# A change to a kernel

A Trainium2 kernel in raw Bass for eight cores. Each change is traced through the code before it is run; then its result is given, and at the end why.

## The inputs

From the reference program:

~~~python
kernel_name = 'mk_prb_d1_jaxref_2048_6394d0'
~~~

The reference program's inputs, by name, type and shape, before any split over the cores:

~~~text
L0_attn_x: float32 [8, 2048, 2048]
L0_attn_Wq: float32 [2048, 2048]
L0_attn_Wk: float32 [2048, 2048]
L0_attn_Wv: float32 [2048, 2048]
L0_attn_Wo: float32 [2048, 2048]
L0_ffn_ln1_w: float32 [2048]
L0_ffn_ln2_w: float32 [2048]
L0_ffn_Wq: float32 [2048, 2048]
L0_ffn_Wk: float32 [2048, 2048]
L0_ffn_Wv: float32 [2048, 2048]
L0_ffn_Wo: float32 [2048, 2048]
L0_ffn_A: float32 [2048, 16]
L0_ffn_B: float32 [16, 8192]
L0_ffn_W_in_base: float32 [8192, 2048]
L0_ffn_W_up_base: float32 [8192, 2048]
L0_ffn_W_down: float32 [2048, 8192]
~~~

## The kernel

This version passes the check below. Parts that the changes do not touch are left out, as marked.

~~~python
import numpy as np
import ml_dtypes
from contextlib import ExitStack
import concourse.bass as bass
import concourse.mybir as mybir
from concourse.bass_utils import run_bass_kernel_spmd
F32 = mybir.dt.float32
BF16 = mybir.dt.bfloat16
U8 = mybir.dt.uint8
AF = mybir.ActivationFunctionType
ALU = mybir.AluOpType
AX = mybir.AxisListType
D = 2048
NT = 2048
H = 16
HD = 128
FF = 8192
NJ = D // 128
NTB = NT // 512
NFC = FF // 128
RSQ_HD = float(1.0 / np.sqrt(HD))
KB = 1024
# ... lines 23 to 27 left out
def host_prep(inputs):
    f = np.float32
    g = {}
    def t_of(key):
        return np.ascontiguousarray(np.asarray(inputs[key], f).T)
    for nm, key in [("wq1t", "L0_attn_Wq"), ("wk1t", "L0_attn_Wk"), ("wo1t", "L0_attn_Wo"),
                    ("wq2t", "L0_ffn_Wq"), ("wk2t", "L0_ffn_Wk"),
                    ("wint", "L0_ffn_W_in_base"), ("wupt", "L0_ffn_W_up_base"),
                    ("wdnt", "L0_ffn_W_down")]:
        g[nm] = _tile_lhsT(t_of(key))
    g["wv1t"] = _tile_lhsT(t_of("L0_attn_Wv"), bm=256)
    g["wo2t"] = _tile_lhsT(np.asarray(inputs["L0_ffn_Wo"], f))
    g["wv2t"] = np.ascontiguousarray(np.asarray(inputs["L0_ffn_Wv"], f).reshape(H, 128, D))
    A = np.asarray(inputs["L0_ffn_A"], f)
    g["a_t"] = np.ascontiguousarray(A.reshape(NJ, 128, 16).transpose(1, 0, 2).reshape(128, NJ * 16))
    b4 = np.zeros((4, 32, FF), f)
    b4[:, 0:16, :] = np.asarray(inputs["L0_ffn_B"], f)
    g["b_t"] = b4.reshape(128, FF)
    g["ln1t"] = np.ascontiguousarray(np.asarray(inputs["L0_ffn_ln1_w"], f).reshape(NJ, 128).T)
    g["ln2t"] = np.ascontiguousarray(np.asarray(inputs["L0_ffn_ln2_w"], f).reshape(NJ, 128).T)
    half = HD // 2
    theta = 10000.0 ** (-np.arange(half, dtype=np.float64) * 2.0 / HD)
    ang = np.arange(NT, dtype=np.float64)[None, :] * theta[:, None]
    g["ropec"] = np.ascontiguousarray(np.concatenate([np.cos(ang), np.cos(ang)], axis=0).astype(f))
# ... lines 52 to 60 stand in the diff
        self.seen = {}
    def wait_ge(self, sem, value):
        if self.seen.get(sem.name, 0) < value:
            self.e.wait_ge(sem, value)
            self.seen[sem.name] = value
def col0(qb, t):
    return max(0, t - 4 * qb) * 128
class Plan:
# ... lines 69 to 71 left out
        self.bank, self.prev, self.user = {}, {}, {}
        self.pj, self.rope, self.vev, self.fold, self.xt = {}, {}, {}, {}, {}
        self.ev2, self.nm = {}, {}
        self.ring, self.at = [5, 6, 7], 0
# ... lines 76 to 95 left out
    def load(self, slot, after=None):
# ... lines 97 to 104 left out
    def take(self, key, bank=None):
        if bank is None:
            bank = self.ring[self.at % len(self.ring)]
            self.at += 1
        self.bank[key] = bank
        self.prev[key] = self.user.get(bank)
        self.user[bank] = key
    def group(self, key):
# ... lines 113 to 115 left out
        for kinds, table in ((("q", "k"), self.rope), (("v",), self.vev), (("woa", "wva"), self.fold),
                             (("wo1",), self.xt), (("q2", "k2"), self.ev2)):
            if kind in kinds:
                table[key] = len(table) + 1
    def first_attention(self):
# ... lines 121 to 130 stand in the diff
            self.load(self.slot[w], key)
        self.steps1 = [([], [], []) for _ in range(self.nt + LAG)]
# ... lines 133 to 167 left out
        self.ring, self.at = list(range(8)), 0
        for ic in range(16):
            for tb in range(1 if ic < 3 else 0, NTB):
                self.group(("wo1", ic, tb))
            self.load(self.slot["wo1", ic], ("wo1", ic, 3))
        for pr in range(8):
            self.take(("vp", pr))
# ... lines 175 to 182 stand in the diff
            out += [(("v", h, pr), j, 0.5) for pr in range(8) for j in range(2 * NJ)]
        return out
    def length(self, key):
        return 2 * NJ if key[0] == "v" else NJ
# ... lines 187 to 259 left out
def ffn_jobs():
    for hf in range(2):
        for ch in range(2):
            for p in range(16):
                yield "gate", hf, ch, p
                yield "up", hf, ch, p
            for ic in range(16):
                yield "down", hf, ch, ic
JOBS = list(ffn_jobs())
PAIR_JOBS = [n for n, job in enumerate(JOBS) if job[0] != "down"]
# ... lines 270 to 283 stand in the diff
    "fw0 fw1 fw2 fs fp sn fv sg gu dn ob ob0 ob1 ob2 ob3 ob4 ob5"
).split()
def build():
    nc = bass.Bass("TRN2", target_bir_lowering=False)
    din = {}
# ... lines 289 to 294 stand in the diff
        ("wo1t", [16, 128, 2048]), ("wq2t", [16, 128, 2048]), ("wk2t", [16, 128, 2048]),
        ("wo2t", [16, 128, 2048]), ("wv2t", [16, 128, 2048]),
        ("wint", [NFC, 128, 2048]), ("wupt", [NFC, 128, 2048]), ("wdnt", [16, 128, 8192]),
        ("a_t", [128, 256]), ("b_t", [128, FF]), ("ln1t", [128, NJ]), ("ln2t", [128, NJ]),
        ("ropec", [128, NT]), ("ropes", [128, NT]),
# ... lines 300 to 305 stand in the diff
    base_sp = nc.dram_tensor("base_sp", [NJ, NTB, 128, 512], F32, kind="Internal").ap()
    th_sp = nc.dram_tensor("th_sp", [16, 1024], F32, kind="Internal").ap()
# ... lines 308 to 313 left out
    plan = Plan()
    tiles, NTL = plan.tiles, plan.nt
    with ExitStack() as ctx:
        NW = 6
        O_XN, O_AO, O_W = 0, 64 * KB, 128 * KB
        O_C = O_W + NW * 4 * KB
        O_A = O_C + 2 * KB
        O_B = O_A + 32 * KB
        TOTAL = O_B + 21 * KB
        start = (nc.sbuf_base + 31) // 32 * 32
        ctx.enter_context(nc.sbuf_tensor("arena", [128, TOTAL], U8))
        def at(name, cols, dt, off, rows=128):
            return nc.alloc_sbuf_tensor_at(name, [rows, cols], dt, offset=start + off)
        XN = [at(f"xn{j}", 2048, BF16, O_XN + j * 4 * KB) for j in range(NJ)]
        AO = [at(f"ao{j}", 2048, BF16, O_AO + j * 4 * KB) for j in range(H)]
        W = [at(f"w{j}", 2048, BF16, O_W + j * 4 * KB) for j in range(NW)]
        c = O_C
        TRI = at("tri", 128, BF16, c)
        ONES = at("ones", 128, BF16, c + 256)
# ... lines 333 to 337 left out
        NEGB = at("negb", H, F32, c + 1920)
        ROPEC = at("ropec_s", 2048, F32, O_A)
        ROPES = at("ropes_s", 2048, F32, O_A + 8 * KB)
        T1 = [at(f"tr{i}", 512, F32, O_A + (16 + 2 * i) * KB) for i in range(2)]
        V = [at(f"v{i}", 2048, BF16, O_A + (20 + 4 * i) * KB) for i in range(3)]
        K1 = [at(f"k{i}", 2048, BF16, O_B + 4 * i * KB) for i in range(2)]
# ... lines 344 to 355 stand in the diff
        WVA = at("wva", 4096, BF16, O_W + 16 * KB)
        AREP = at("arep", 2048, F32, O_A + 24 * KB)
        XT = [at(f"xt{i}", 512, F32, O_B + 2 * i * KB) for i in range(4)]
        RX = [at(f"rx{i}", 512, F32, O_A + (16 + 2 * i) * KB) for i in range(2)]
# ... lines 360 to 386 left out
        ps = [ctx.enter_context(nc.psum_tensor(f"ps{i}", [128, 512], F32)) for i in range(8)]
        S = {n: ctx.enter_context(nc.semaphore(f"s_{n}")) for n in SEMS}
# ... lines 389 to 396 left out
        def blk(tb):
            return slice(tb * 512, (tb + 1) * 512)
        def arm_no(h, qb):
            return 2 * (4 * h + qb)
# ... lines 401 to 408 stand in the diff
        base_at, count_n = {}, [0, 0, 0, 0]
        n_early = n_late = 0
        for key in plan.xt:
# ... lines 412 to 432 left out
        def _(e):
            pe = Once(e)
            def bank_free(key):
                old = plan.prev[key]
# ... lines 437 to 444 stand in the diff
                    pe.wait_ge(S["vev"], 2 * plan.vev[old])
                elif k in ("woa", "wva"):
                    pe.wait_ge(S["fold"], plan.fold[old])
                elif k == "wo1":
                    pe.wait_ge(S["xt"], plan.xt[old])
                elif k == "qk":
                    pe.wait_ge(S["sq"], old[1] + 1)
                elif k == "dn":
                    pe.wait_ge(S["arm"], arm_no(old[1], old[2]) + 1)
                elif k == "sv":
                    pe.wait_ge(S["arm"], arm_no(old[1], old[2]) + 2)
                elif k == "vp":
                    pe.wait_ge(S["vpe"], 2 * old[1] + 2)
                elif k in ("q2", "k2"):
                    pe.wait_ge(S["ev2"], plan.ev2[old])
                elif k == "nm":
                    pe.wait_ge(S["nr"], plan.nm[old])
                elif k == "qk2":
                    pe.wait_ge(S["ex"], old[1] + 1)
                elif k == "sv2":
                    pe.wait_ge(S["mod"], mod_no(old[1], old[2]))
# ... lines 466 to 483 stand in the diff
                    bank_free(key)
# ... lines 485 to 491 stand in the diff
                    h, pr = key[1], key[2]
# ... lines 493 to 499 stand in the diff
                    w = weight(("wo2", key[1]))
                    pe.wait_ge(S["at"], 16)
                    m = e.matmul(ps[b][:, 0:16], w[:, j * 128:(j + 1) * 128], AT[:, j * 16:(j + 1) * 16],
                                 start=j == 0, stop=j == NJ - 1)
                elif kind == "wva":
                    h = key[1]
                    w = weight(("wv2", h))
                    pe.wait_ge(S["fold"], plan.fold["woa", h])
                    m = e.matmul(ps[b][:, j * 16:(j + 1) * 16], w[:, j * 128:(j + 1) * 128],
                                 WOA[:, h * 16:(h + 1) * 16], start=True, stop=True)
                else:
                    ic, tb = key[1], key[2]
                    w = weight(("wo1", ic))
                    pe.wait_ge(S["arm"], arm_no(j, tb) + 2)
                    m = e.matmul(ps[b][:], w[:, j * 128:(j + 1) * 128], AO[j][:, blk(tb)],
                                 start=j == 0, stop=j == H - 1)
                if j == plan.length(key) - 1:
                    m.then_inc(S["pj"], 1)
            def poly_qk(i):
                h, qb, t = tiles[i]
                o = col0(qb, t)
                pe.wait_ge(S["rope"], 3 * max(plan.rope["k", h, t // 4], plan.rope["q", h, qb]))
# ... lines 522 to 524 left out
            def poly_sv(i):
                h, qb, t = tiles[i]
                o = col0(qb, t)
                sv, first, last = plan.bank["sv", h, qb], t == 0, t == 4 * qb + 3
# ... lines 529 to 536 left out
                if first:
                    bank_free(("sv", h, qb))
                e.matmul(ps[sv][:, o:512], V[h % 3][:, t * 128:(t + 1) * 128], s4[:, o:512], start=first, stop=last)
# ... lines 540 to 552 stand in the diff
                if i < NTL:
                    poly_qk(i)
                for key, j in mid:
                    proj(key, j)
# ... lines 557 to 564 left out
            for pr in range(8):
                b = plan.bank["vp", pr]
                bank_free(("vp", pr))
                pe.wait_ge(S["fold"], plan.fold["wva", H - 1])
                for u in range(2):
                    k = 2 * pr + u
                    for jc in range(NJ):
                        pe.wait_ge(S["h1"], jc + 1)
# ... lines 573 to 575 left out
            def proj2(key, j):
# ... lines 577 to 581 left out
                if key[0] == "nm":
                    n = plan.nm[key]
                    pe.wait_ge(S["qsq"], n)
                    e.matmul(ps[b][:], ONES[:], QSQ[(n - 1) % 2][:], start=True, stop=True).then_inc(S["nm"], 1)
# ... lines 586 to 600 left out
            def soft_sv(i):
                h, qb, t = tiles[i]
                o = col0(qb, t)
                sv, first, last = plan.bank["sv2", h, qb], t == 0, t == 4 * qb + 3
# ... lines 605 to 715 left out
                else:
                    pair(n, job)
# ... lines 718 to 743 stand in the diff
                act.wait_ge(S["pj"], plan.pj[key])
                for h in (h0, h0 + 1):
                    if h >= 3:
                        act.wait_ge(S["sv"], plan.last_tile(h - 3) + 1)
                    dst = V[h % 3][:, pr * 256:(pr + 1) * 256].rearrange("p (u c) -> p u c", u=2)
                    e.activation(out=dst, in_=src[:, :, (h - h0) * 128:(h - h0 + 1) * 128],
                                 func=AF.Copy).then_inc(S["vev"], 1)
            def ends(units):
                for key, j in units:
                    if key[0] == "v" and j == 2 * NJ - 1:
                        v_copy(key)
# ... lines 755 to 766 stand in the diff
            def poly_pow(i):
                h, qb, t = tiles[i]
# ... lines 769 to 771 left out
                e.activation(out=S4[i % 5][:, o:512], in_=Z[i % 3][:, o:512], func=AF.Square).then_inc(S["pwa"], 1)
            def poly_rec(h, qb):
                n = arm_no(h, qb)
                act.wait_ge(S["arm"], n + 1)
# ... lines 776 to 789 stand in the diff
                    poly_sq(i)
# ... lines 791 to 800 left out
            for pr in range(8):
                act.wait_ge(S["vp"], pr + 1)
                for u in range(2):
                    e.activation(out=vpv[:, 2 * pr + u, :, 0:16],
                                 in_=ps[plan.bank["vp", pr]][:, u * 256:(u + 1) * 256].rearrange(
                                     "p (h c) -> p h c", h=H), func=AF.Copy).then_inc(S["vpe"], 1)
            def norm_end(h):
                act.wait_ge(S["nfd"], 4 * h + 3)
                e.activation(out=NMX[:, 0:1], in_=NMX[:, 0:1], func=AF.Ln).then_inc(S["nfa"], 1)
                act.wait_ge(S["nfa"], 2 * h + 1)
                e.activation(out=NMX[:, 0:1], in_=NMX[:, 0:1], func=AF.Exp, scale=0.5).then_inc(S["nfa"], 1)
# ... lines 812 to 815 left out
            def soft_exp(i):
# ... lines 817 to 824 left out
                e.activation(out=PT[i % 5][:, o:512], in_=ps[QKB2[i % 3]][:, o:512], func=AF.Exp, scale=RSQ_HD,
                             bias=NEGB[:, h:h + 1]).then_inc(S["ex"], 1)
# ... lines 827 to 848 left out
            act.wait_ge(S["mod"], mod_no(H - 1, 3))
            e.activation(out=MOD[0:16, :], in_=MOD[0:16, :], func=AF.Tanh).then_inc(S["th"], 1)
            def snap(k, which, bank):
                act.wait_ge(S["fp"], 7 * k + "431".index(which) + 1)
                e.activation(out=SN[k % 2][which][:], in_=ps[bank][:], func=AF.Copy).then_inc(S["sn"], 1)
            def silu(dst, src):
                e.activation(out=dst, in_=src, func=AF.Silu).then_inc(S["sg"], 1)
# ... lines 856 to 881 left out
        def _(e):
# ... lines 883 to 922 stand in the diff
                p, t1 = ps[plan.bank[key]], T1[(n - 1) % 2]
                dst = qtile(h) if which == "q" else K1[h % 2]
                dve.wait_ge(S["pj"], plan.pj[key])
                dve.wait_ge(S["rc"], 16)
                dve.wait_ge(S["rs"], 16)
                e.tensor_tensor(out=t1[0:64, :], in0=p[64:128, :], in1=ROPES[64:128, blk(tb)], op=ALU.mult)
                e.tensor_tensor(out=t1[64:128, :], in0=p[0:64, :], in1=ROPES[0:64, blk(tb)],
                                op=ALU.mult).then_inc(S["rope"], 1)
                dve.wait_ge(S["rope"], 3 * n - 2)
                e.tensor_tensor(out=p[:], in0=p[:], in1=ROPEC[:, blk(tb)], op=ALU.mult).then_inc(S["rope"], 1)
# ... lines 933 to 938 stand in the diff
                dve.wait_ge(S["pj"], plan.pj[key])
# ... lines 940 to 945 left out
            def wo1_out(key):
# ... lines 947 to 952 left out
                e.tensor_tensor(out=XT[n][:], in0=ps[plan.bank[key]][:], in1=MREP[:, blk(tb)],
                                op=ALU.subtract).then_inc(S["xt"], 1)
# ... lines 955 to 963 left out
            def poly_pow(i):
# ... lines 965 to 968 left out
                e.tensor_tensor(out=S4[i % 5][:, o:512], in0=Z[i % 3][:, o:512], in1=Z[i % 3][:, o:512],
                                op=ALU.mult).then_inc(S["pwd"], 1)
            def poly_out(h, qb, i):
# ... lines 972 to 974 left out
                e.tensor_scalar_max(out=ARM[:], in0=ps[4][:], scalar1=1e-6).then_inc(S["arm"], 1)
# ... lines 976 to 989 stand in the diff
                    dve.wait_ge(S["p2"], 16)
# ... lines 991 to 999 left out
            for ic in range(16):
# ... lines 1001 to 1003 left out
                dve.wait_ge(S["ln1"], 16)
# ... lines 1005 to 1007 left out
                e.scalar_tensor_tensor(out=XN[ic][:], in0=XN[ic][:], scalar=LN1[:, ic:ic + 1], in1=RSHREP[:],
                                       op0=ALU.mult, op1=ALU.mult).then_inc(S["h1"], 1)
            dve.wait_ge(S["pj"], plan.pj["wo1", 15, 3])
            e.memset(vp32[:, 0:4096], ONES_PAIR).then_inc(S["vpm"], 1)
            def q2_out(key):
                which, h, tb = key
# ... lines 1014 to 1018 left out
                e.tensor_copy(out=dst[h % 2][:, blk(tb)], in_=ps[plan.bank[key]][:]).then_inc(S["ev2"], 1)
            def norm_max(key):
                h, col = key[1], key[2]
                dve.wait_ge(S["nm"], plan.nm[key])
                dve.wait_ge(S["nfd"], 4 * h)
                e.reduce_max(out=NMX[:, col:col + 1], in_=ps[plan.bank[key]][:], axis=AX.X).then_inc(S["nr"], 1)
            def norm_end(h):
# ... lines 1026 to 1030 left out
                e.tensor_tensor(out=NMX[:, 0:1], in0=NMX[:, 0:1], in1=NMX[:, 4:5],
                                op=ALU.mult).then_inc(S["nfd"], 1)
# ... lines 1033 to 1151 left out
            def blocks(n, job):
# ... lines 1153 to 1168 left out
                else:
# ... lines 1170 to 1172 left out
                    e.tensor_tensor(out=g0[:, blk(1)], in0=SG["12"][:], in1=b["12"][:],
                                    op=ALU.mult).then_inc(S["gu"], 1)
                    e.tensor_tensor(out=g1[:, blk(0)], in0=SG["21"][:], in1=b["21"][:],
                                    op=ALU.mult).then_inc(S["gu"], 1)
# ... lines 1177 to 1181 left out
                if kind == "up":
                    dve.wait_ge(S["fv"], f + 4)
                    e.tensor_tensor(out=g0[:, blk(0)], in0=SG["11"][:], in1=sn["4"][:],
                                    op=ALU.mult).then_inc(S["gu"], 1)
# ... lines 1186 to 1188 left out
                if kind == "up":
                    dve.wait_ge(S["fv"], f + 6)
                    e.tensor_tensor(out=g1[:, blk(1)], in0=SG["22"][:], in1=sn["3"][:],
                                    op=ALU.mult).then_inc(S["gu"], 1)
# ... lines 1193 to 1215 left out
        def _(e):
            gp = Once(e)
            def wload(name):
# ... lines 1219 to 1236 stand in the diff
                    wload(name)
            def ends(units):
                for key, j in units:
                    if j == plan.length(key) - 1:
                        freed(key)
            def poly_mask(i):
# ... lines 1243 to 1245 left out
                gp.wait_ge(S["tri"], 16)
                if i % 2 == 0:
                    gp.wait_ge(S["pwa"], i // 2 + 1)
                else:
# ... lines 1250 to 1259 stand in the diff
                if 1 <= i <= NTL:
                    h, qb, t = tiles[i - 1]
# ... lines 1262 to 1267 left out
            gp.wait_ge(S["pj"], plan.pj["wo1", 15, 3])
            e.memset(vp32[:, 4096:8192], ONES_PAIR).then_inc(S["vpz"], 1)
            e.memset(vp32[:, 8192:8256], ONES_PAIR).then_inc(S["vpz"], 1)
            for name in plan.frees["vp", 7]:
                gp.wait_ge(S["vp"], 8)
                wload(name)
            n_sq = 0
            def square(key):
                which, h, tb = key
                src = (Q2 if which == "q2" else K2)[h % 2][:, blk(tb)]
                n = plan.ev2[key]
                for k in range(4):
                    gp.wait_ge(S[f"xd{k}"], count_n[k])
                gp.wait_ge(S["ev2"], n)
                gp.wait_ge(S["nm"], n - 2)
                e.tensor_tensor(out=QSQ[(n - 1) % 2][:], in0=src, in1=src, op=ALU.mult).then_inc(S["qsq"], 1)
            def ends2(units):
                for key, j in units:
                    if key[0] in ("q2", "k2") and j == NJ - 1:
                        square(key)
                        for name in plan.frees.get(key, []):
                            gp.wait_ge(S["pj2"], plan.ev2[key])
                            wload(name)
            def soft_mask(i):
# ... lines 1292 to 1294 left out
                gp.wait_ge(S["ex"], i + 1)
                e.tensor_tensor(out=pt[:, o:o + 128], in0=pt[:, o:o + 128], in1=TRI[:],
                                op=ALU.mult).then_inc(S["msk2"], 1)
            def load_first():
                gp.wait_ge(S["pj2"], ALL2)
                for n in range(NR):
                    for u in range(2):
                        src = din["wint" if JOBS[n][0] == "gate" else "wupt"][2 * JOBS[n][3] + u]
                        e.dma_start(out=R[n][:, u * 2048:(u + 1) * 2048], in_=src).then_inc(S[f"fw{n}"], 16)
# ... lines 1304 to 1314 left out
            def load_b(g):
                if g >= 2:
                    gp.wait_ge(S["fp"], 7 * (4 * (g - 2) + 3))
                gp.wait_ge(S[f"bb{g % 2}"], 16 * (g // 2))
                hg = g % 16
                e.dma_start(out=BB[g % 2][:], in_=din["b_t"][:, hg * 512:(hg + 1) * 512]).then_inc(S[f"bb{g % 2}"], 16)
            def load_job(n):
                kind, hf, ch, p = JOBS[n]
                slot = S[f"fw{n % NR}"]
                if n >= NR:
                    if JOBS[n - NR][0] == "down":
                        gp.wait_ge(S["dn"], 2 * DOWN_NO[n - NR] + 2)
                    else:
                        gp.wait_ge(S["fp"], 7 * (PAIR_NO[n - NR] + 1))
                    gp.wait_ge(slot, raw_done(n) - 32)
                for u in range(2):
                    if kind == "down":
                        src = din["wdnt"][p][:, (2 * ch + u) * 2048:(2 * ch + u + 1) * 2048]
                    else:
                        src = din["wint" if kind == "gate" else "wupt"][32 * ch + 2 * p + u]
                    e.dma_start(out=R[n % NR][:, u * 2048:(u + 1) * 2048], in_=src).then_inc(slot, 16)
            gp.wait_ge(S["mod"], mod_no(H - 1, 3))
            gp.wait_ge(S["sv2"], NTL)
# ... lines 1338 to 1345 left out
                    if g < 32:
                        load_b(g)
# ... lines 1348 to 1394 stand in the diff
                e.dma_start(out=AREP[:], in_=rows_sp[0].partition_broadcast(128)).then_inc(S["p2"], 16)
            def base_out(key):
                n, done = base_at[key]
                sp.wait_ge(S["xt"], plan.xt[key])
# ... lines 1399 to 1409 left out
            def residual_load(n):
# ... lines 1411 to 1414 left out
                e.dma_start(out=RX[r][:], in_=xT[ic * 128:(ic + 1) * 128, blk(tb)]).then_inc(S[f"rx{r}"], 16)
# ... lines 1416 to 1423 left out
            def h2_rows(hf):
# ... lines 1425 to 1430 left out
                for i in range(2):
                    sp.wait_ge(S[f"rh{i}"], 16 * hf)
                    e.dma_start(out=RSH[hf][i][:], in_=rows_sp[2, blk(2 * hf + i)].partition_broadcast(128)).then_inc(
                        S[f"rh{i}"], 16)
            def load_piece(kind, j, hf, dst, sem, before):
                jc = j if kind in ("b11", "b12") else 8 + j
# ... lines 1437 to 1492 left out
            for m in range(128):
                if m == 64:
                    for i in range(2):
# ... lines 1496 to 1498 left out
                        e.dma_start(out=THL[0:16, :], in_=th_sp[:, blk(i)]).then_inc(S["thl"], 16)
# ... lines 1500 to 1512 left out
                            n_second += 1
            for r in range(6):
# ... lines 1515 to 1526 stand in the diff
    return np.stack(outs)
~~~

## The check

Each version is built for the chip and then run in the instruction-level simulator with its race detector on. The run must end, and the outputs must be finite and agree with the reference within bounds. A version can fail by a data race, a semaphore race, a deadlock, NaN or inf, wrong values, a read of memory that it has not written, or a refusal by the build. The simulator fills memory that was never written with NaN and refuses most reads of bytes that still belong to an earlier tile.

## Change 1, to the kernel above

~~~diff
--- before.py
+++ after.py
@@ -52,9 +52,10 @@
     g["ropes"] = np.ascontiguousarray(np.concatenate([np.sin(ang), -np.sin(ang)], axis=0).astype(f))
     i = np.arange(128)
     g["trim"] = (i[:, None] <= i[None, :]).astype(f).astype(ml_dtypes.bfloat16)
+    g["ident"] = np.eye(128, dtype=f).astype(ml_dtypes.bfloat16)
     x = np.asarray(inputs["L0_attn_x"], f)
-    xts = [np.ascontiguousarray(x[c].T) for c in range(x.shape[0])]
-    return g, xts
+    xs = [(np.ascontiguousarray(x[c]), np.ascontiguousarray(x[c].T)) for c in range(x.shape[0])]
+    return g, xs
 class Once:
     def __init__(self, e):
         self.e = e
@@ -121,10 +122,11 @@
         self.frees = {}
         for s in range(4):
             self.load(s)
-        for tb in range(NTB):
-            self.take(("stat1", tb), (0, 2)[tb % 2])
-            self.take(("stat2", tb), (1, 3)[tb % 2])
-            for key in self.first_keys(tb):
+        for what, key in LN_ORDER:
+            if what == "turn":
+                for u in range(2):
+                    self.take(("turn", key, u), 2 * (key % 2) + u)
+            elif what == "first":
                 self.group(key)
         for w, key in ((("q1", 0), ("q", 0, 3)), (("k1", 0), ("k", 0, 3)),
                        (("v1", 0, 0), ("v", 0, 7)), (("v1", 0, 1), ("v", 0, 7))):
@@ -175,8 +177,6 @@
         self.load(4, ("vp", 7))
         self.load(5, ("vp", 7))
     rows_step = 40 * (H - 1) + 4 + 3
-    def first_keys(self, tb):
-        return [("q", 0, tb), ("k", 0, tb), ("v", 0, 2 * tb), ("v", 0, 2 * tb + 1)]
     def fill_first(self, h):
         out = [((w, h, tb), j, 1.0) for w in "qk" for tb in range(NTB) for j in range(NJ)]
         if h % 2 == 0:
@@ -270,14 +270,28 @@
 PAIR_NO = {n: k for k, n in enumerate(PAIR_JOBS)}
 DOWN_NO = {n: k for k, n in enumerate(n for n, job in enumerate(JOBS) if job[0] == "down")}
 NR = 3
-LN_ORDER = [("stats", 0), ("row", 0), ("stats", 1), ("norm", 0), ("load", 2), ("row", 1), ("first", 0),
-            ("stats", 2), ("norm", 1), ("load", 3), ("row", 2), ("first", 1), ("stats", 3), ("norm", 2),
-            ("row", 3), ("first", 2), ("norm", 3), ("first", 3)]
+def layernorm_order():
+    for t in range(NT // 128):
+        yield "norm", t
+        if t:
+            yield from turned(t - 1)
+    yield from turned(NT // 128 - 1)
+def turned(t):
+    yield "turn", t
+    if t % 2 == 0 and t:
+        yield "first", ("v", 0, t // 2 - 1)
+    if t % 4 == 0 and t:
+        yield "first", ("q", 0, t // 4 - 1)
+    if t % 4 == 1 and t > 1:
+        yield "first", ("k", 0, t // 4 - 1)
+    if t == NT // 128 - 1:
+        yield from [("first", ("v", 0, 7)), ("first", ("q", 0, 3)), ("first", ("k", 0, 3))]
+LN_ORDER = list(layernorm_order())
 LAG = 3
 QKB2 = (0, 1, 4)
 SEMS = (
-    "tri ln1 ln2 rc rs at const x00 x01 x02 x03 x10 x11 x12 x13 w0 w1 w2 w3 w4 w5 "
-    "xb xs stat row rowa r0 r1 r2 nx xn xo0 xo1 xo2 xo3 "
+    "tri idn ln1 ln2 rc rs at const x0 x1 x2 x3 x4 x5 w0 w1 w2 w3 w4 w5 "
+    "bn bnv std nrm turn rows rowa r0 r1 r2 xn xo0 xo1 xo2 xo3 "
     "pj rope vev fold qk sq pwa pwd msk sv arm rec p0 p1 p2 arep xt xd0 xd1 xd2 xd3 h1 "
     "vpm vpz vp vpe pj2 ev2 qsq nm nr nfd nfa qk2 ex msk2 sv2 rec2 mod rx0 rx1 rb0 rb1 res "
     "rh0 rh1 xi0 xi1 xp0 xp1 xp2 xp3 xp4 xp5 xp6 xp7 h2 m2z bb0 bb1 th ths thl lin m2 "
@@ -289,6 +303,7 @@
     def dram_in(name, shape, dt=F32):
         din[name] = nc.dram_tensor(name, list(shape), dt, kind="ExternalInput").ap()
         return din[name]
+    xN = dram_in("xn", [NT, D])
     xT = dram_in("xt", [D, NT])
     for n, shape in [
         ("wq1t", [16, 128, 2048]), ("wk1t", [16, 128, 2048]), ("wv1t", [8, 128, 4096]),
@@ -300,6 +315,7 @@
     ]:
         dram_in(n, shape)
     dram_in("trim", [128, 128], BF16)
+    dram_in("ident", [128, 128], BF16)
     outT = nc.dram_tensor("outt", [D, NT], F32, kind="ExternalOutput").ap()
     xn_sp = nc.dram_tensor("xn_sp", [NJ, 128, NT], BF16, kind="Internal").ap()
     rows_sp = nc.dram_tensor("rows_sp", [3, NT], F32, kind="Internal").ap()
@@ -344,12 +360,19 @@
         S4 = [at(f"sa{i}", 512, BF16, O_B + (8 + i) * KB) for i in range(5)]
         Z = [at(f"z{i}", 512, F32, O_B + (13 + 2 * i) * KB) for i in range(3)]
         ARM = at("arm", 512, F32, O_B + 19 * KB)
-        XF = [[at(f"xf{p}{g}", 2048, F32, O_AO + (32 * p + 8 * g) * KB) for g in range(4)] for p in range(2)]
-        RSM = [(at("rsa", 512, F32, O_A + 28 * KB), at("mra", 512, F32, O_A + 30 * KB)),
-               (at("rsb", 512, F32, O_B + 4 * KB), at("mrb", 512, F32, O_B + 6 * KB))]
-        XB = [at(f"xb{i}", 512, BF16, O_B + (13 + i) * KB) for i in range(4)]
-        XS = [at(f"xs{i}", 512, BF16, O_B + (8 + i) * KB) for i in range(4)]
-        TV = [at("tva", 512, F32, O_B + 17 * KB), at("tvb", 512, F32, O_B + 19 * KB)]
+        XF = [at(f"xf{i}", 2048, F32, O_AO + 8 * i * KB) for i in range(6)]
+        XM = [at(f"xm{i}", 2048, BF16, O_AO + (48 + 4 * i) * KB) for i in range(3)]
+        c = O_AO + 60 * KB
+        IDENT = at("ident_s", 128, BF16, c)
+        BNS = [at(f"bns{i}", 24, F32, c + 256 + 96 * i) for i in range(2)]
+        MV = at("mv", 32, F32, c + 448)
+        VE = at("ve", 16, F32, c + 576)
+        NM = at("nm", 16, F32, c + 640)
+        RS = at("rs16", 16, F32, c + 704)
+        NB = at("nb16", 16, F32, c + 768)
+        MR = at("mr16", 16, F32, c + 832)
+        RSH16 = at("rsh16", 16, F32, c + 896)
+        XNALL = at("xnall", 16 * 2048, BF16, O_XN)
         Q0 = at("q0", 2048, BF16, O_W + 5 * 4 * KB)
         RSHREP = at("rshrep", 2048, F32, O_A)
         MREP = at("mrep", 2048, F32, O_A + 8 * KB)
@@ -401,8 +424,10 @@
         def mod_no(h, qb):
             n = 4 * h + qb
             return n + 1 if h == 0 else 4 + 2 * (n - 4) + 2
-        def x_done(tb):
-            return 16 * (tb // 2 + 1)
+        NTT = NT // 128
+        def x_done(t):
+            return 16 * (t // 6 + 1)
+        xnv = XNALL[:].rearrange("p (j t) -> p j t", j=NJ)
         def res_store(ic, tb):
             n = 4 * ic + tb
             return S[f"rb{n % 2}"], 16 * (2 * (n // 2) + 2)
@@ -437,8 +462,8 @@
                 if old is None:
                     return
                 k = old[0]
-                if k in ("stat1", "stat2"):
-                    pe.wait_ge(S["row"], 8 * old[1] + 3)
+                if k == "turn":
+                    pe.wait_ge(S["xn"], 2 * old[1] + old[2] + 1)
                 elif k in ("q", "k"):
                     pe.wait_ge(S["rope"], 3 * plan.rope[old])
                 elif k == "v":
@@ -466,18 +491,16 @@
             def weight(name):
                 pe.wait_ge(S[f"w{plan.slot[name]}"], plan.wval[name])
                 return W[plan.slot[name]]
-            def stats(tb):
-                s1, s2 = plan.bank["stat1", tb], plan.bank["stat2", tb]
-                pe.wait_ge(S["const"], 1)
-                bank_free(("stat1", tb))
-                bank_free(("stat2", tb))
-                for jc in range(NJ):
-                    n = tb * NJ + jc
-                    pe.wait_ge(S["xb"], n + 1)
-                    e.matmul(ps[s1][:], ONES[:], XB[jc % 4][:], start=jc == 0, stop=jc == NJ - 1)
-                    pe.wait_ge(S["xs"], n + 1)
-                    e.matmul(ps[s2][:], ONES[:], XS[jc % 4][:], start=jc == 0,
-                             stop=jc == NJ - 1).then_inc(S["stat"], 1)
+            def turn(t):
+                pe.wait_ge(S["idn"], 16)
+                pe.wait_ge(S["nrm"], t + 1)
+                for u in range(2):
+                    bank_free(("turn", t, u))
+                    p = ps[plan.bank["turn", t, u]][:].bitcast(BF16)
+                    for j in range(8):
+                        m = e.transpose(p[:, j * 128:(j + 1) * 128],
+                                        XM[t % 3][:, (8 * u + j) * 128:(8 * u + j + 1) * 128], IDENT[:])
+                    m.then_inc(S["turn"], 1)
             def proj(key, j):
                 kind, b = key[0], plan.bank[key]
                 if j == 0:
@@ -485,7 +508,7 @@
                 if kind in ("q", "k"):
                     w = weight(plan.weight_of(key))
                     tb = key[2]
-                    pe.wait_ge(S["xn"], tb * NJ + 4 * (j // 4) + 4)
+                    pe.wait_ge(S["xn"], 2 * (4 * tb + 3) + j // 8 + 1)
                     m = e.matmul(ps[b][:], w[:, j * 128:(j + 1) * 128], XN[j][:, blk(tb)],
                                  start=j == 0, stop=j == NJ - 1)
                 elif kind == "v":
@@ -493,7 +516,7 @@
                     u, jc = j // NJ, j % NJ
                     t = 2 * pr + u
                     w = weight(("v1", h // 2, jc // 8))
-                    pe.wait_ge(S["xn"], t // 4 * NJ + 4 * (jc // 4) + 4)
+                    pe.wait_ge(S["xn"], 2 * t + jc // 8 + 1)
                     m = e.matmul(ps[b][:, u * 256:(u + 1) * 256], XN[jc][:, t * 128:(t + 1) * 128],
                                  w[:, (jc % 8) * 256:(jc % 8 + 1) * 256], start=jc == 0, stop=jc == NJ - 1)
                 elif kind == "woa":
@@ -540,13 +563,12 @@
                 if first:
                     bank_free(("dn", h, qb))
                 e.matmul(ps[4][:, o:512], ONES[:], s4[:, o:512], start=first, stop=last).then_inc(S["sv"], 1)
-            for what, tb in LN_ORDER:
-                if what == "stats":
-                    stats(tb)
+            for what, key in LN_ORDER:
+                if what == "turn":
+                    turn(key)
                 elif what == "first":
-                    for key in plan.first_keys(tb):
-                        for j in range(plan.length(key)):
-                            proj(key, j)
+                    for j in range(plan.length(key)):
+                        proj(key, j)
             for i, (pre, mid, post) in enumerate(plan.steps1):
                 for key, j in pre:
                     proj(key, j)
@@ -718,26 +740,30 @@
         @block.scalar
         def _(e):
             act = Once(e)
-            e.dma_start(out=ROPEC[:], in_=din["ropec"]).then_inc(S["rc"], 16)
-            e.dma_start(out=ROPES[:], in_=din["ropes"]).then_inc(S["rs"], 16)
-            def stats(tb):
-                for jc in range(NJ):
-                    n, g, r = tb * NJ + jc, jc // 4, jc % 4
-                    src = XF[tb % 2][g][:, r * 512:(r + 1) * 512]
-                    act.wait_ge(S[f"x{tb % 2}{g}"], x_done(tb))
-                    act.wait_ge(S["stat"], n - 3)
-                    e.activation(out=XB[r][:], in_=src, func=AF.Copy).then_inc(S["xb"], 1)
-                    e.activation(out=XS[r][:], in_=src, func=AF.Square).then_inc(S["xs"], 1)
-            def row(tb):
-                rs, tv = RSM[tb % 2][0], TV[tb % 2]
-                act.wait_ge(S["row"], 8 * tb + 4)
-                e.activation(out=rs[:], in_=rs[:], func=AF.Ln).then_inc(S["rowa"], 1)
-                act.wait_ge(S["rowa"], 4 * tb + 1)
-                e.activation(out=rs[:], in_=rs[:], func=AF.Exp, scale=-0.5).then_inc(S["rowa"], 1)
-                act.wait_ge(S["row"], 8 * tb + 8)
-                e.activation(out=tv[:], in_=tv[:], func=AF.Ln).then_inc(S["rowa"], 1)
-                act.wait_ge(S["rowa"], 4 * tb + 3)
-                e.activation(out=tv[:], in_=tv[:], func=AF.Exp, scale=-0.5).then_inc(S["rowa"], 1)
+            def norm(t):
+                rs = RS[:, t:t + 1]
+                act.wait_ge(S["bnv"], 2 * t + 2)
+                e.activation(out=rs, in_=VE[:, t:t + 1], func=AF.Ln).then_inc(S["std"], 1)
+                act.wait_ge(S["std"], 3 * t + 1)
+                e.activation(out=rs, in_=rs, func=AF.Exp, scale=-0.5).then_inc(S["std"], 1)
+                act.wait_ge(S["std"], 3 * t + 2)
+                e.activation(out=NB[:, t:t + 1], in_=NM[:, t:t + 1], func=AF.Copy, scale=rs).then_inc(S["std"], 1)
+                act.wait_ge(S["std"], 3 * t + 3)
+                act.wait_ge(S[f"x{t % 6}"], x_done(t))
+                act.wait_ge(S["turn"], 2 * (t - 2))
+                e.activation(out=XM[t % 3][:], in_=XF[t % 6][:], func=AF.Identity, scale=rs,
+                             bias=NB[:, t:t + 1]).then_inc(S["nrm"], 1)
+            def turned_copy(t):
+                for u in range(2):
+                    act.wait_ge(S["turn"], 2 * t + u + 1)
+                    p = ps[plan.bank["turn", t, u]][:].bitcast(BF16)
+                    e.activation(out=xnv[:, 8 * u:8 * u + 8, t * 128:(t + 1) * 128],
+                                 in_=p.rearrange("p (j t) -> p j t", j=8), func=AF.Copy).then_inc(S["xn"], 1)
+            def second_std():
+                act.wait_ge(S["rows"], 4)
+                e.activation(out=RSH16[:], in_=RSH16[:], func=AF.Ln).then_inc(S["rowa"], 1)
+                act.wait_ge(S["rowa"], 1)
+                e.activation(out=RSH16[:], in_=RSH16[:], func=AF.Exp, scale=-0.5).then_inc(S["rowa"], 1)
             def v_copy(key):
                 h0, pr = key[1], key[2]
                 src = ps[plan.bank[key]][:].rearrange("p (u c) -> p u c", u=2)
@@ -755,12 +781,9 @@
             def poly_sq(i):
                 h, qb, t = tiles[i]
                 o = col0(qb, t)
-                if i < 3:
-                    for r in range(3):
-                        act.wait_ge(S[f"r{r}"], 64)
-                elif (i - 3) % 2 == 0:
+                if i >= 3 and (i - 3) % 2 == 0:
                     act.wait_ge(S["pwa"], (i - 3) // 2 + 1)
-                else:
+                elif i >= 3:
                     act.wait_ge(S["pwd"], (i - 3) // 2 + 1)
                 act.wait_ge(S["qk"], i + 1)
                 e.activation(out=Z[i % 3][:, o:512], in_=ps[i % 2][:, o:512], func=AF.Square).then_inc(S["sq"], 1)
@@ -776,14 +799,14 @@
                 e.activation(out=ARM[:], in_=ARM[:], func=AF.Ln).then_inc(S["rec"], 1)
                 act.wait_ge(S["rec"], n + 1)
                 e.activation(out=ARM[:], in_=ARM[:], func=AF.Exp, scale=-1.0).then_inc(S["rec"], 1)
-            for what, tb in LN_ORDER:
-                if what == "stats":
-                    stats(tb)
-                elif what == "row":
-                    row(tb)
-                elif what == "first":
-                    for pr in (2 * tb, 2 * tb + 1):
-                        v_copy(("v", 0, pr))
+            for what, key in LN_ORDER:
+                if what == "norm":
+                    norm(key)
+                elif what == "turn":
+                    turned_copy(key)
+                elif key[0] == "v":
+                    v_copy(key)
+            second_std()
             for i, (pre, mid, post) in enumerate(plan.steps1):
                 ends(pre)
                 if i < NTL:
@@ -883,40 +906,25 @@
             dve = Once(e)
             e.memset(ONES[:], 1.0).then_inc(S["const"], 1)
             e.memset(AT[:], 0.0).then_inc(S["const"], 1)
-            def row(tb):
-                rs, mr = RSM[tb % 2]
-                tv = TV[tb % 2]
-                s1, s2 = plan.bank["stat1", tb], plan.bank["stat2", tb]
-                n = 8 * tb
-                dve.wait_ge(S["stat"], NJ * (tb + 1))
-                if tb >= 2:
-                    for r in range(3):
-                        dve.wait_ge(S[f"r{r}"], 16 * (tb - 1))
-                    dve.wait_ge(S["xn"], NJ * (tb - 1))
-                e.tensor_scalar_mul(out=mr[:], in0=ps[s1][:], scalar1=1.0 / D).then_inc(S["row"], 1)
-                dve.wait_ge(S["row"], n + 1)
-                e.tensor_tensor(out=tv[:], in0=mr[:], in1=mr[:], op=ALU.mult).then_inc(S["row"], 1)
-                dve.wait_ge(S["row"], n + 2)
-                e.scalar_tensor_tensor(out=tv[:], in0=ps[s2][:], scalar=1.0 / D, in1=tv[:], op0=ALU.mult,
-                                       op1=ALU.subtract).then_inc(S["row"], 1)
-                dve.wait_ge(S["row"], n + 3)
-                e.tensor_scalar_add(out=rs[:], in0=tv[:], scalar1=1e-5).then_inc(S["row"], 1)
-                dve.wait_ge(S["rowa"], 4 * tb + 2)
-                e.tensor_tensor(out=mr[:], in0=mr[:], in1=rs[:], op=ALU.mult).then_inc(S["row"], 1)
-                e.tensor_tensor(out=tv[:], in0=tv[:], in1=rs[:], op=ALU.mult).then_inc(S["row"], 1)
-                dve.wait_ge(S["row"], n + 6)
-                e.tensor_tensor(out=tv[:], in0=tv[:], in1=rs[:], op=ALU.mult).then_inc(S["row"], 1)
-                dve.wait_ge(S["row"], n + 7)
-                e.tensor_scalar_add(out=tv[:], in0=tv[:], scalar1=1e-6).then_inc(S["row"], 1)
-            def norm(tb):
-                rs = RSM[tb % 2][0]
-                dve.wait_ge(S["rowa"], 4 * tb + 2)
-                dve.wait_ge(S["stat"], NJ * (tb + 1))
-                for jc in range(NJ):
-                    g, r = jc // 4, jc % 4
-                    src = XF[tb % 2][g][:, r * 512:(r + 1) * 512]
-                    dve.wait_ge(S[f"x{tb % 2}{g}"], x_done(tb))
-                    e.tensor_tensor(out=src, in0=src, in1=rs[:], op=ALU.mult).then_inc(S["nx"], 1)
+            def stats(t):
+                x, bns = XF[t % 6], BNS[t % 2]
+                dve.wait_ge(S[f"x{t % 6}"], x_done(t))
+                for q in range(4):
+                    e.bn_stats(out=bns[:, 6 * q:6 * q + 6], in_=x[:, q * 512:(q + 1) * 512]).then_inc(S["bn"], 1)
+                dve.wait_ge(S["bn"], 5 * t + 4)
+                e.bn_aggr(out=MV[:, 2 * t:2 * t + 2], in_=bns[:]).then_inc(S["bn"], 1)
+                dve.wait_ge(S["bn"], 5 * t + 5)
+                e.tensor_scalar_add(out=VE[:, t:t + 1], in0=MV[:, 2 * t + 1:2 * t + 2], scalar1=1e-5).then_inc(S["bnv"], 1)
+                e.tensor_scalar_mul(out=NM[:, t:t + 1], in0=MV[:, 2 * t:2 * t + 1], scalar1=-1.0).then_inc(S["bnv"], 1)
+            def rows():
+                dve.wait_ge(S["std"], 3 * NTT)
+                e.tensor_scalar_mul(out=MR[:], in0=NB[:], scalar1=-1.0).then_inc(S["rows"], 1)
+                e.tensor_tensor(out=RSH16[:], in0=MV[:].rearrange("p (t c) -> p t c", c=2)[:, :, 1], in1=RS[:],
+                                op=ALU.mult).then_inc(S["rows"], 1)
+                dve.wait_ge(S["rows"], 2)
+                e.tensor_tensor(out=RSH16[:], in0=RSH16[:], in1=RS[:], op=ALU.mult).then_inc(S["rows"], 1)
+                dve.wait_ge(S["rows"], 3)
+                e.tensor_scalar_add(out=RSH16[:], in0=RSH16[:], scalar1=1e-6).then_inc(S["rows"], 1)
             def rope(key):
                 which, h, tb = key
                 n = plan.rope[key]
@@ -933,6 +941,9 @@
                 dve.wait_ge(S["rope"], 3 * n - 1)
                 if which == "k" and h >= 2:
                     dve.wait_ge(S["qk"], plan.last_tile(h - 2) + 1)
+                if which == "q" and h == H - 1:
+                    for r in range(3):
+                        dve.wait_ge(S[f"r{r}"], 16)
                 e.tensor_tensor(out=dst[:, blk(tb)], in0=p[:], in1=t1[:], op=ALU.add).then_inc(S["rope"], 1)
             def fold(key):
                 h, p = key[1], ps[plan.bank[key]]
@@ -976,14 +987,13 @@
                 dve.wait_ge(S["rec"], n + 2)
                 e.tensor_tensor(out=AO[h][:, blk(qb)], in0=ps[plan.bank["sv", h, qb]][:], in1=ARM[:],
                                 op=ALU.mult).then_inc(S["arm"], 1)
-            for what, tb in LN_ORDER:
-                if what == "row":
-                    row(tb)
-                elif what == "norm":
-                    norm(tb)
-                elif what == "first":
-                    rope(("q", 0, tb))
-                    rope(("k", 0, tb))
+            stats(0)
+            for what, key in LN_ORDER:
+                if what == "norm" and key + 1 < NTT:
+                    stats(key + 1)
+                elif what == "first" and key[0] != "v":
+                    rope(key)
+            rows()
             for i, (pre, mid, post) in enumerate(plan.steps1):
                 ends(pre)
                 if i == plan.rows_step:
@@ -1219,18 +1229,11 @@
                 slot = plan.slot[name]
                 gp.wait_ge(S[f"w{slot}"], plan.wval[name] - 16)
                 e.dma_start(out=W[slot][:], in_=weight_src(name)).then_inc(S[f"w{slot}"], 16)
-            for s in range(4):
+            for s, x in ((2, 0), (3, 0), (0, 2), (1, 2)):
+                gp.wait_ge(S[f"x{x}"], 16)
                 wload(plan.weights[s])
             gp.wait_ge(S["const"], 2)
             e.dma_start(out=AT[:, 0:256], in_=din["a_t"]).then_inc(S["at"], 16)
-            def norm(tb):
-                mr = RSM[tb % 2][1]
-                gp.wait_ge(S["row"], 8 * tb + 5)
-                for jc in range(NJ):
-                    src = XF[tb % 2][jc // 4][:, (jc % 4) * 512:(jc % 4 + 1) * 512]
-                    gp.wait_ge(S["nx"], tb * NJ + jc + 1)
-                    e.tensor_tensor(out=XN[jc][:, blk(tb)], in0=src, in1=mr[:],
-                                    op=ALU.subtract).then_inc(S["xn"], 1)
             def freed(key):
                 for name in plan.frees.get(key, []):
                     gp.wait_ge(S["pj"], plan.pj[key])
@@ -1250,10 +1253,7 @@
                     gp.wait_ge(S["pwd"], i // 2 + 1)
                 e.tensor_tensor(out=s4[:, o:o + 128], in0=s4[:, o:o + 128], in1=TRI[:],
                                 op=ALU.mult).then_inc(S["msk"], 1)
-            for what, tb in LN_ORDER:
-                if what == "norm":
-                    norm(tb)
-            for key in plan.first_keys(3):
+            for key in (("v", 0, 7), ("q", 0, 3), ("k", 0, 3)):
                 freed(key)
             for i, (pre, mid, post) in enumerate(plan.steps1):
                 ends(pre)
@@ -1348,47 +1348,42 @@
         @block.sync
         def _(e):
             sp = Once(e)
+            def load_x(t):
+                if t >= 6:
+                    sp.wait_ge(S["nrm"], t - 5)
+                    sp.wait_ge(S[f"x{t % 6}"], x_done(t - 6))
+                e.dma_start(out=XF[t % 6][:], in_=xN[t * 128:(t + 1) * 128, :]).then_inc(S[f"x{t % 6}"], 16)
+            load_x(0)
+            e.dma_start(out=IDENT[:], in_=din["ident"]).then_inc(S["idn"], 16)
+            for t in range(1, 5):
+                load_x(t)
+            e.dma_start(out=ROPEC[:], in_=din["ropec"]).then_inc(S["rc"], 16)
+            e.dma_start(out=ROPES[:], in_=din["ropes"]).then_inc(S["rs"], 16)
+            for t in range(5, NTT):
+                load_x(t)
             e.dma_start(out=TRI[:], in_=din["trim"]).then_inc(S["tri"], 16)
             e.dma_start(out=LN1[:], in_=din["ln1t"]).then_inc(S["ln1"], 16)
             e.dma_start(out=LN2[:], in_=din["ln2t"]).then_inc(S["ln2"], 16)
-            def load_x(tb):
-                for g in range(4):
-                    if tb >= 2:
-                        sp.wait_ge(S["xn"], (tb - 2) * NJ + 4 * g + 4)
-                        sp.wait_ge(S[f"x{tb % 2}{g}"], x_done(tb - 2))
-                    e.dma_start(out=XF[tb % 2][g][:].rearrange("p (j t) -> p j t", j=4),
-                                in_=xT[g * 512:(g + 1) * 512, blk(tb)].rearrange("(j p) t -> p j t", p=128)
-                                ).then_inc(S[f"x{tb % 2}{g}"], 16)
-            def rows_out(tb):
-                (rs, mr), tv = RSM[tb % 2], TV[tb % 2]
-                sp.wait_ge(S["r0"], 16 * tb)
-                sp.wait_ge(S["rowa"], 4 * tb + 2)
-                e.dma_start(out=rows_sp[0:1, blk(tb)], in_=rs[0:1, :]).then_inc(S["r0"], 16)
-                sp.wait_ge(S["r1"], 16 * tb)
-                sp.wait_ge(S["row"], 8 * tb + 5)
-                e.dma_start(out=rows_sp[1:2, blk(tb)], in_=mr[0:1, :]).then_inc(S["r1"], 16)
-                sp.wait_ge(S["r2"], 16 * tb)
-                sp.wait_ge(S["rowa"], 4 * tb + 4)
-                e.dma_start(out=rows_sp[2:3, blk(tb)], in_=tv[0:1, :]).then_inc(S["r2"], 16)
+            def rows_out():
+                sp.wait_ge(S["std"], 3 * NTT)
+                e.dma_start(out=rows_sp[0].rearrange("(t p) -> p t", p=128), in_=RS[:]).then_inc(S["r0"], 16)
+                sp.wait_ge(S["rows"], 1)
+                e.dma_start(out=rows_sp[1].rearrange("(t p) -> p t", p=128), in_=MR[:]).then_inc(S["r1"], 16)
+                sp.wait_ge(S["rowa"], 2)
+                e.dma_start(out=rows_sp[2].rearrange("(t p) -> p t", p=128), in_=RSH16[:]).then_inc(S["r2"], 16)
             def xn_out(tb):
+                sp.wait_ge(S["xn"], 8 * (tb + 1))
                 for jc in range(NJ):
                     r = jc % 4
-                    sp.wait_ge(S["xn"], tb * NJ + 4 * (jc // 4) + 4)
                     sp.wait_ge(S[f"xo{r}"], 16 * (4 * tb + jc // 4))
                     e.dma_start(out=xn_sp[jc][:, blk(tb)], in_=XN[jc][:, blk(tb)]).then_inc(S[f"xo{r}"], 16)
-            load_x(0)
-            load_x(1)
-            for what, tb in LN_ORDER:
-                if what == "row":
-                    rows_out(tb)
-                elif what == "norm":
-                    xn_out(tb)
-                elif what == "load":
-                    load_x(tb)
+            for tb in range(NTB):
+                xn_out(tb)
+            rows_out()
             def load_rows():
                 sp.wait_ge(S["rope"], 3 * plan.rope["k", H - 1, 3])
                 for r in range(3):
-                    sp.wait_ge(S[f"r{r}"], 64)
+                    sp.wait_ge(S[f"r{r}"], 16)
                 e.dma_start(out=RSHREP[:], in_=rows_sp[2].partition_broadcast(128)).then_inc(S["p0"], 16)
                 e.dma_start(out=MREP[:], in_=rows_sp[1].partition_broadcast(128)).then_inc(S["p1"], 16)
                 sp.wait_ge(S["sv"], plan.last_tile(14) + 1)
@@ -1515,12 +1510,12 @@
                 sp.wait_ge(S[f"ob{r}"], 16 * 2 * len(range(r, 128, 6)))
     return nc
 def kernel(**inputs):
-    g, xts = host_prep(inputs)
+    g, xs = host_prep(inputs)
     nc = build()
     in_maps = []
     for c in range(8):
         m = dict(g)
-        m["xt"] = xts[c]
+        m["xn"], m["xt"] = xs[c]
         in_maps.append(m)
     res = run_bass_kernel_spmd(nc, in_maps, core_ids=list(range(8)))
     outs = [np.ascontiguousarray(np.asarray(r["outt"], np.float32).T) for r in res.results]
~~~

### Trace

1. The diff, in order.
 - Host: adds `ident`, and `xn` (x untransposed) beside `xt`.
 - Plan: the `stat1`/`stat2` takes become `("turn", t, u)` on bank `2*(t%2)+u`; `LN_ORDER` goes per 128-token tile.
 - SEMS: x00..x13, xb, xs, stat, row, nx go; idn, x0..x5, bn, bnv, std, nrm, turn, rows come.
 - SBUF: XF x6, XM x3, IDENT and small tiles over AO; XNALL over XN.
 - PE: transposes replace ones-matmul statistics; xn thresholds change.
 - ACT: norm, PSUM copies, second_std. DVE: bn statistics, rows, an r wait in rope. GpSimd: gated weight loads, norm removed. SP: new load order, rows_out, xn_out.

2. Space. XF fills AO+0..48 KB, XM 48..60 KB. From 60 KB: IDENT 256 bytes, BNS at 256 and 352 (96 each) ending at 448, MV 128 to 576, then VE, NM, RS, NB, MR, RSH16 at 64 each, ending at 960. All of it sits inside AO[15]'s 4 KB. XNALL is 16*2048*2 = 64 KB, exactly XN. The total does not grow.

3. Semaphore count: 13 names go (eight x, five others) and 13 come. Unseen users of the removed names cannot be judged; every printed user is edited.

4. Statistics on DVE. `bn_stats` covers four runs of 512 into 6 columns each, 24 in all; `bn_aggr` waits `5*t+4`, and the adds wait `5*t+5`. For t=0 these are 4 and 5; for t=15, 79 and 80. Can BNS[t%2] be overwritten early? Tile t ends by waiting for its own aggregation, so t+2 cannot precede it. MV column 2t is the mean and 2t+1 the variance, as used.

5. ACT norm. Ln, Exp and Copy increment std to 3t+1, 3t+2, 3t+3, each waited before its consumer. The results are rs = (var+1e-5)^-0.5 and NB = -mean*rs, so Identity gives (x-mean)*rs. The Trainium skill allows `[128,1]` scale and bias pointers; the Copy takes only a scale pointer. XM[t%3] was last read by turn t-3, whose final count is 2(t-3)+2 = 2(t-2), the wait written. At t=3 that is 2, as needed.

6. XF reuse. `load_x(6)` waits nrm 1 and x0 16. nrm 1 follows bnv 2, hence DVE's reads of XF[0] are over too. At t=15: nrm 10 means tile 9 is normalized, and 15-6 = 9. GpSimd's `gp.wait_ge(S["x0"], 16)`: could load 6 meet it? Load 6 is issued only after SP has seen 16, so load 0 alone supplies that count.

7. Transposes. Each writes 128 bf16 columns of a `bitcast(BF16)` bank: 8*128*2 = 2048 bytes, one bank. The Trainium skill's PSUM page says transposes write the input dtype uncast, and 2-byte elements go in pairs as 4-byte words; here the step is one, the count even and starts are 256-byte aligned, so every element lands at its address. They overwrite, so flags and cleared bits lose nothing.

8. Bank release. Turn (t,u) finds (t-2,u) before it and waits xn 2(t-2)+u+1. ACT increments xn after copying u=0, then u=1, so that count is exact. ACT reading bank 0 while PE writes bank 1 touches different banks. Later qk and sv use banks 0 to 3; `k,0,3` waits xn 2*15+2 = 32 at j=8, after every copy, and PE issues it before any steps1 work. Closed.

9. XN readers. q/k at tb=0, j=8 waits 2*3+1+1 = 8: tile 3, half 1. v at t=2, jc=0 waits 5. `xn_out(3)` waits 32. XNALL's slice `[8u:8u+8, t*128..]` is the same bytes as XN[8u..8u+7]. The xo counts stay `16*(4*tb+jc//4)`.

10. Deadlock between PE, ACT and DVE? ACT runs norm 0, norm 1, copy 0, norm 2, copy 1, norm 3, copy 2, v_copy 0. PE runs turn 0, 1, 2, v0, turn 3. Turn 2 needs norm 2 and copy 0; v0 needs xn 4, from copy 1, which precedes ACT's wait for v0. DVE reaches rope q0 after stats 6, by which time norm 4 and turn 4 are not blocked. ROPEC is issued after load 4 and before any gated load. The ring goes v0:5, v1:6, q0:7, k0:5, v2:6, v3:7, each previous user drained on an engine that has reached it. At the end v7, q3, k3 precede `second_std` and `rows`. Plan, PE, ACT and DVE share one order, so pj, rope and vev numbers agree. No cycle appears.

11. Removed waits. `pe.wait_ge(S["const"], 1)` is gone, yet the dn matmul reads ONES. Who orders it? `poly_qk` waits rope, incremented by DVE after the ONES memset; the Trainium skill says the VectorE queue is strict FIFO, and rope already lets one increment cover an earlier uncounted half-write. The r2 wait in `poly_sq` guarded Z against the old TV in O_B; nothing early lives there now, and the old RSM that r0 and r1 covered is gone too. GpSimd's AT load still waits const 2.

12. Rows. RSH16 becomes var*rs*rs+1e-6 and then its power -0.5; MR = -NB = mean*rs, matching the old formulas. Waits rows 2, 3, 4 and rowa 1, 2 order the in-place steps. The DMAs store `[128,16]` through `"(t p) -> p t"`, a strided DRAM last dim. Is that refused? The Trainium skill's DMA page says such a dim lowers to one descriptor per element: slow, about 128 per engine, far from the limit. Whether the builder wants an explicit permission cannot be seen in the printed lines.

13. AO overwritten while the small tiles are live? AO[15] is written only for head 15, first by its q rope, which waits r0..r2 at 16 before that write. AO[0..14] cover XF and XM, whose last readers precede the first write there, by head 1's q rope, through xn and pj. Load_rows waits r at 16, one DMA each.

14. Forecast: no fault found. The riskiest new access is the small-tile storage inside AO[15], closed by `dve.wait_ge(S[f"r{r}"], 16)`. The remaining doubt is a builder refusal of the strided row stores or a left-out use of a removed name. A pass is expected.

Verdict before the run: it passes the check (chance of passing: 77 in 100).

### Result

The version was refused by the build.

~~~text
ValueError: Your last dimension for rows_sp ap.ap=[[1, 128], [128, 16]] isn't contiguous! This results in O(n) DMAs for 1 element each. Fix or silence with `dma_start(..., allow_slow_non_contiguous=True)` or `with nc.allow_non_contiguous_dma(reason=...)`, which add [1, 1] padding
  line 1514, in kernel: nc = build()
  line 1348, in build: @block.sync
  line 1382, in _: rows_out()
  line 1369, in rows_out: e.dma_start(out=rows_sp[0].rearrange("(t p) -> p t", p=128), in_=RS[:]).then_inc(S["r0"], 16)
~~~

## Trying a fix

Step 12 raised this: `[[1, 128], [128, 16]]` is its `"(t p) -> p t"` view in `rows_out`, 16 elements 128 apart; all three row stores share it. The `[128,16]` tiles need an fp32 transpose on chip before contiguous stores; adjacent tiles and bank 4, unused before the first dn, supply one.

~~~diff
--- before.py
+++ after.py
@@ -373,4 +373,7 @@
         MR = at("mr16", 16, F32, c + 832)
         RSH16 = at("rsh16", 16, F32, c + 896)
+        ROW64 = at("row64", 64, F32, c + 704)
+        IDF = at("idf", 128, F32, c + 960)
+        ROWT = at("rowt", 128, F32, c + 1472, rows=64)
         XNALL = at("xnall", 16 * 2048, BF16, O_XN)
         Q0 = at("q0", 2048, BF16, O_W + 5 * 4 * KB)
@@ -570,4 +573,9 @@
                     for j in range(plan.length(key)):
                         proj(key, j)
+            pe.wait_ge(S["std"], 3 * NTT)
+            pe.wait_ge(S["rows"], 5)
+            pe.wait_ge(S["rowa"], 2)
+            e.matmul(ps[4][0:64, 0:128], ROW64[:], IDF[:], start=True, stop=True).then_inc(S["turn"], 1)
+            pe.wait_ge(S["rows"], 6)
             for i, (pre, mid, post) in enumerate(plan.steps1):
                 for key, j in pre:
@@ -926,4 +934,8 @@
                 dve.wait_ge(S["rows"], 3)
                 e.tensor_scalar_add(out=RSH16[:], in0=RSH16[:], scalar1=1e-6).then_inc(S["rows"], 1)
+                dve.wait_ge(S["idn"], 16)
+                e.tensor_copy(out=IDF[:], in_=IDENT[:]).then_inc(S["rows"], 1)
+                dve.wait_ge(S["turn"], 2 * NTT + 1)
+                e.tensor_copy(out=ROWT[:], in_=ps[4][0:64, 0:128]).then_inc(S["rows"], 1)
             def rope(key):
                 which, h, tb = key
@@ -1366,10 +1378,8 @@
             e.dma_start(out=LN2[:], in_=din["ln2t"]).then_inc(S["ln2"], 16)
             def rows_out():
-                sp.wait_ge(S["std"], 3 * NTT)
-                e.dma_start(out=rows_sp[0].rearrange("(t p) -> p t", p=128), in_=RS[:]).then_inc(S["r0"], 16)
-                sp.wait_ge(S["rows"], 1)
-                e.dma_start(out=rows_sp[1].rearrange("(t p) -> p t", p=128), in_=MR[:]).then_inc(S["r1"], 16)
-                sp.wait_ge(S["rowa"], 2)
-                e.dma_start(out=rows_sp[2].rearrange("(t p) -> p t", p=128), in_=RSH16[:]).then_inc(S["r2"], 16)
+                sp.wait_ge(S["rows"], 6)
+                e.dma_start(out=rows_sp[0].rearrange("(t p) -> t p", p=128), in_=ROWT[0:16, :]).then_inc(S["r0"], 16)
+                e.dma_start(out=rows_sp[1].rearrange("(t p) -> t p", p=128), in_=ROWT[32:48, :]).then_inc(S["r1"], 16)
+                e.dma_start(out=rows_sp[2].rearrange("(t p) -> t p", p=128), in_=ROWT[48:64, :]).then_inc(S["r2"], 16)
             def xn_out(tb):
                 sp.wait_ge(S["xn"], 8 * (tb + 1))
~~~

Each store now writes 16 contiguous runs of 128 elements. `IDF` and `ROWT` end at 1984 bytes inside AO[15], still guarded by r0..r2. `turn` reaches 33, `rows` 6, with no new semaphore; PE waits for the bank 4 copy before steps1. The risks are the builder's handling of the fp32 matmul, the aliased view `ROW64`, and a race that the refusal hid, such as the removed `const` wait. A pass is more likely than not. Chance of passing: 73 in 100.

The patched version read memory that it had not written, or went out of bounds.

~~~text
RuntimeError: Attempt to read data for sbuf tensor xn0_43 (id: 7) accessed memory that's potentially conflicting with
  - xnall_129 (line 342, 
~~~

### A second try, on top of the first

The first fault is gone: the row stores build. The run now refuses a read of `xn0_43`, the handle `XN[0]`, whose bytes `xnall_129` wrote. The change made `turned_copy` write through `xnv` over `XNALL`, while the matmuls in `proj` and the stores in `xn_out` read the same bytes through `XN`. The semaphores order the two, but ownership follows the handle written, so step 9's "same bytes" does not license the read. The write has to go through the handle later read: eight copies per half, `xn` raised by the last, keep every count. Left-out users of `XN` then stay as they were. The first patch has the same slip: `ROW64` reads bytes written as `RS`, `NB`, `MR` and `RSH16`. Three matmuls on the tiles' own handles replace it, in 384 columns of bank 4.

~~~diff
--- before.py
+++ after.py
@@ -373,8 +373,6 @@
         MR = at("mr16", 16, F32, c + 832)
         RSH16 = at("rsh16", 16, F32, c + 896)
-        ROW64 = at("row64", 64, F32, c + 704)
         IDF = at("idf", 128, F32, c + 960)
-        ROWT = at("rowt", 128, F32, c + 1472, rows=64)
-        XNALL = at("xnall", 16 * 2048, BF16, O_XN)
+        ROWT = at("rowt", 384, F32, c + 1472, rows=16)
         Q0 = at("q0", 2048, BF16, O_W + 5 * 4 * KB)
         RSHREP = at("rshrep", 2048, F32, O_A)
@@ -431,5 +429,4 @@
         def x_done(t):
             return 16 * (t // 6 + 1)
-        xnv = XNALL[:].rearrange("p (j t) -> p j t", j=NJ)
         def res_store(ic, tb):
             n = 4 * ic + tb
@@ -576,5 +573,7 @@
             pe.wait_ge(S["rows"], 5)
             pe.wait_ge(S["rowa"], 2)
-            e.matmul(ps[4][0:64, 0:128], ROW64[:], IDF[:], start=True, stop=True).then_inc(S["turn"], 1)
+            for r, src in enumerate((RS, MR, RSH16)):
+                m = e.matmul(ps[4][0:16, r * 128:(r + 1) * 128], src[:], IDF[:], start=True, stop=True)
+            m.then_inc(S["turn"], 1)
             pe.wait_ge(S["rows"], 6)
             for i, (pre, mid, post) in enumerate(plan.steps1):
@@ -766,6 +765,8 @@
                     act.wait_ge(S["turn"], 2 * t + u + 1)
                     p = ps[plan.bank["turn", t, u]][:].bitcast(BF16)
-                    e.activation(out=xnv[:, 8 * u:8 * u + 8, t * 128:(t + 1) * 128],
-                                 in_=p.rearrange("p (j t) -> p j t", j=8), func=AF.Copy).then_inc(S["xn"], 1)
+                    for j in range(8):
+                        m = e.activation(out=XN[8 * u + j][:, t * 128:(t + 1) * 128],
+                                         in_=p[:, j * 128:(j + 1) * 128], func=AF.Copy)
+                    m.then_inc(S["xn"], 1)
             def second_std():
                 act.wait_ge(S["rows"], 4)
@@ -937,5 +938,5 @@
                 e.tensor_copy(out=IDF[:], in_=IDENT[:]).then_inc(S["rows"], 1)
                 dve.wait_ge(S["turn"], 2 * NTT + 1)
-                e.tensor_copy(out=ROWT[:], in_=ps[4][0:64, 0:128]).then_inc(S["rows"], 1)
+                e.tensor_copy(out=ROWT[:], in_=ps[4][0:16, 0:384]).then_inc(S["rows"], 1)
             def rope(key):
                 which, h, tb = key
@@ -1379,7 +1380,7 @@
             def rows_out():
                 sp.wait_ge(S["rows"], 6)
-                e.dma_start(out=rows_sp[0].rearrange("(t p) -> t p", p=128), in_=ROWT[0:16, :]).then_inc(S["r0"], 16)
-                e.dma_start(out=rows_sp[1].rearrange("(t p) -> t p", p=128), in_=ROWT[32:48, :]).then_inc(S["r1"], 16)
-                e.dma_start(out=rows_sp[2].rearrange("(t p) -> t p", p=128), in_=ROWT[48:64, :]).then_inc(S["r2"], 16)
+                e.dma_start(out=rows_sp[0].rearrange("(t p) -> t p", p=128), in_=ROWT[:, 0:128]).then_inc(S["r0"], 16)
+                e.dma_start(out=rows_sp[1].rearrange("(t p) -> t p", p=128), in_=ROWT[:, 128:256]).then_inc(S["r1"], 16)
+                e.dma_start(out=rows_sp[2].rearrange("(t p) -> t p", p=128), in_=ROWT[:, 256:384]).then_inc(S["r2"], 16)
             def xn_out(tb):
                 sp.wait_ge(S["xn"], 8 * (tb + 1))
~~~

Each byte is now read through the handle that wrote it, and the counts of `xn`, `turn` and `rows` are unchanged. `ROWT` ends 3008 bytes past the base of AO[15], inside it. The three outputs use separate columns, so a cleared bit loses no data. Two doubts remain: a left-out line may use `XNALL`, and one increment now covers eight copies, as one already covers eight transposes. Neither outweighs the case for a pass. Chance of passing: 76 in 100.

The patched version passed the check.

The run confirms, in the simulator only and not on a chip, that the patched version builds and passes. The patch cures the refusal: each row store now writes contiguous runs. The message also names a permission that would have let the strided stores build, so the transpose is a choice and not the only way past the refusal. The patch gives up the single copy per half through `xnv`, and PE now waits for `rows` 6 before steps1. The eight copies that replace the single one answer only the simulator's ownership rule: the waits on `xn` already ordered the writes through `XNALL` before the reads through `XN`. The second try's doubt about a left-out use of `XNALL` was empty, since change 1 adds that name and left-out lines are lines that the changes do not touch. No run tested the split of `ROW64` alone, since the previous run stopped at `XN`.

## Why change 1 failed

The deciding rule for the first fault comes from the message: the builder refuses a DMA whose last dimension is not contiguous unless the call or an enclosing context permits it, and no such permission is printed around these stores. Before the change, `rows_out` stored `rs[0:1, :]` into `rows_sp[0:1, blk(tb)]`, contiguous on both sides.

The second fault was hidden behind the refusal. Its rule comes from the simulator: it refuses most reads of bytes written through one tensor handle when they go through an overlapping handle allocated apart from it, whatever the semaphores order. Before the change, GpSimd wrote `XN[jc][:, blk(tb)]` through the same handles that PE and the stores read.

On a chip. The build refuses this version, so no program exists and nothing reaches a chip.

The trace in hindsight. Step 12 went wrong. It saw the strided last dimension and asked "Is that refused?", then set the descriptor count against the hardware limit and left the builder's permission as something that "cannot be seen". Step 14 turned that open question into a pass. The printed code decides the shape, and none of the three `dma_start` calls has a permission argument.

Step 9 was right about the addresses of `XNALL` and `XN`, but it took equal bytes as enough. The first try's run refused exactly that read. Step 2 likewise counted the space of `XNALL` without asking which handle owns the bytes.

Step 11 holds. It took the in-order VectorE queue, and the half-write that `rope` already leaves uncounted, as proof that the `ONES` memset had landed before PE reads it. The Trainium skill's VectorE page says the flush between instructions is no data-visibility fence, but what it reports is a VectorE read directly behind the write with no semaphore, and here PE reads only after a wait on `rope`, which later VectorE instructions raise. The patched version passes without `pe.wait_ge(S["const"], 1)`. It does add PE waits on `rows`, so its pass does not test the `rope` order by itself.

To carry over. When a change gives a DMA a rearranged or strided view, write out the step and count of the view's last dimension, and if that dimension is not contiguous look for the builder's explicit permission on that `dma_start` or in a context around it. A descriptor count under the hardware limit does not answer that check. When a change adds a handle over bytes that another handle already covers, check also that each read goes through the handle that made the write.
